# A change to a kernel

A Trainium2 kernel in raw Bass. Each change is traced through the code before it is run; then its result is given, and at the end why.

## The inputs

The reference program's inputs, by name, type and shape:

~~~text
x: float32 [2, 1024, 256]
itok_B_0_7: int32 [2]
itok_B_0_8: int32 [2]
itok_B_0_15: int32 [2]
L0_cond_weight: float32 [8, 256, 256]
L0_cond_bias: float32 [8, 256]
L1_cond_W1: float32 [10, 256, 64]
L1_cond_b1: float32 [10, 64]
L1_cond_W2: float32 [10, 64, 256]
L1_cond_b2: float32 [10, 256]
L1_cond_gamma: float32 [10, 256]
L1_cond_beta: float32 [10, 256]
L2_cond_fc1_w: float32 [1024, 256]
L2_cond_fc1_b: float32 [1024]
L2_cond_fc2_w: float32 [192, 1024]
L2_cond_fc2_b: float32 [192]
L2_cond_experts_w: float32 [16, 64, 1024]
L2_cond_experts_b: float32 [16, 64]
L3_cond_wi: float32 [1024, 256]
L3_cond_wo: float32 [256, 1024]
L3_cond_common_wi_a: float32 [16, 256]
L3_cond_common_wi_b: float32 [1024, 16]
L3_cond_common_wo_a: float32 [16, 1024]
L3_cond_common_wo_b: float32 [256, 16]
L3_cond_experts_wi_a: float32 [8, 16, 256]
L3_cond_experts_wi_b: float32 [8, 1024, 16]
L3_cond_experts_wo_a: float32 [8, 16, 1024]
L3_cond_experts_wo_b: float32 [8, 256, 16]
~~~

## The kernel

This version passes the check below. Parts that the changes do not touch are left out, as marked.

~~~python
from contextlib import ExitStack
import concourse.bass as bass
from concourse import mybir
ALU = mybir.AluOpType
ACT = mybir.ActivationFunctionType
F32 = mybir.dt.float32
F32R = mybir.dt.float32r
I32 = mybir.dt.int32
P = 128
ALPHA = 2.0
LN_EPS = 1e-5
RAW_SLOTS = 5
LOADS_AHEAD = 4
RES_SLOTS = 3
HID_SLOTS = 3
WARM_UP = 14
KEEP_WARM = 18, 10
RANK2 = 32
PHASES = [(2, 0), (2, 1), (3, 0), (2, 2), (3, 1), (2, 3), (3, 2), (3, 3)]
CHUNKS = 8
LAG = 2
def make_plan():
    w0_, fc1_0, fc1_1, fc2_0, fc2_1 = ((0, piece) for piece in ("w0", "fc1_0", "fc1_1", "fc2_0", "fc2_1"))
    plan = [("x_in", 0), ("w_plain", w0_), ("x_in_lo", 0), ("w_hi", w0_), ("w_lo", w0_), ("x_copy", 0), ("x_in", 1),
            ("l0", 0), ("x_in_lo", 1), ("x_copy", 1), ("bias", 0), ("w_adapt", 0), ("l0", 1), ("x1", 0), ("x1_hi", 0),
            ("x1_lo", 0), ("l1a", 0), ("x1", 1), ("h1", 0), ("w_plain", fc1_0), ("h1_lo", 0),
            ("l1b", 0), ("w_plain", fc1_1), ("x1_hi", 1), ("w_hi", fc1_0), ("w_lo", fc1_0), ("s", 0), ("ln_in", 0), ("w_hi", fc1_1), ("x1_lo", 1),
            ("w_plain", fc2_0), ("w_plain", fc2_1), ("ln_norm", 0), ("w_lo", fc1_1), ("w_hi", fc2_0), ("w_lo", fc2_0), ("x2_base", 0),
            ("ln_out", 0), ("x2", 0), ("x2_hi", 0), ("x2_lo", 0), ("w_hi", fc2_1), ("w_lo", fc2_1), ("l1a", 1)]
    extra = {}
    def put(at, name, arg):
        extra.setdefault(at, []).append((name, arg))
    def put_front(tile, first):
        for name, at in (("x_in", 0), ("x_in_lo", 0), ("x_copy", 0), ("l0", 2), ("x1", 2), ("x1_hi", 3), ("x1_lo", 4), ("l1a", 5),
                         ("h1", 5), ("h1_lo", 6), ("l1b", 6), ("s", 6), ("ln_in", 7), ("ln_norm", 8), ("x2_base", 8), ("ln_out", 9), ("x2", 10), ("x2_hi", 11),
                         ("x2_lo", 12)):
            put(first + at, name, tile)
    def put_merged(batch, first, step):
        for n, piece in enumerate(("wi_0", "wi_1", "wo_0", "wo_1")):
            put(first + step * n, "w_lora", (batch, piece))
            put(first + step * n + 1, "w_split", (batch, piece))
    for at, name in ((0, "h1"), (0, "h1_lo"), (2, "l1b"), (2, "s"), (3, "ln_in"), (4, "x2_base"), (4, "ln_norm"),
                     (5, "ln_out"), (5, "x2"), (6, "x2_hi"), (7, "x2_lo")):
        put(at, name, 1)
    put(7, "lora_a", 0)
    put(6, "bias", 1)
    put(9, "lora_b_wi", 0)
    put(10, "lora_b_wo", 0)
    for at, piece in ((7, "wi_0"), (8, "wi_1"), (9, "wo_0"), (10, "wo_1")):
        put(at, "w_turn", (0, piece))
    put_merged(0, 11, 1)
    for at, piece in ((5, "w0"), (18, "fc2_1")):
        put(at, "w_plain", (1, piece))
        put(at, "w_hi", (1, piece))
        put(at + 1, "w_lo", (1, piece))
    put(9, "w_adapt", 1)
    put_front(2, 11)
    put_front(3, 27)
    put(28, "lora_a", 1)
    put(30, "lora_b_wi", 1)
    put(32, "lora_b_wo", 1)
    put_merged(1, 41, 2)
    for ph, (layer, tile) in enumerate(PHASES):
        if layer == 3:
            put(CHUNKS * ph + CHUNKS + LAG, "out", tile)
    total = CHUNKS * len(PHASES)
    for g in range(total + LAG + 2):
        if g < total:
            plan.append(("up", g))
        if 1 <= g <= total:
            plan.append(("hid_lo", g - 1))
        if g >= LAG + 1 and (g - LAG - 1) % CHUNKS == CHUNKS - 1:
            plan.append(("res_lo", (g - LAG - 1) // CHUNKS))
        plan += extra.get(g, [])
        if LAG <= g < total + LAG:
            plan.append(("down", g - LAG))
            if (g - LAG) % CHUNKS == CHUNKS - 1:
                plan.append(("res", (g - LAG) // CHUNKS))
    return plan
PLAN = make_plan()
PAIR_STAGES = ("bias", "x_in", "w_plain", "l0", "l1a", "l1b", "ln_in", "ln_out", "lora_b_wi", "lora_b_wo",
               "w_turn", "w_lora", "out")
PAIR_NO = {stage: n for n, stage in enumerate(s for s in PLAN if s[0] in PAIR_STAGES)}
FIRST_UP = PLAN.index(("up", 0))
def make_areas():
    areas, last, count = {}, {}, [0, 0]
    for stage in PAIR_NO:
        early = (stage[0] in ("w_plain", "bias") or stage == ("l0", 0)) and PLAN.index(stage) < FIRST_UP
        area = 3 - count[1] % 2 if early else count[0] % 2
        count[early] += 1
        areas[stage] = (area, last.get(area))
        last[area] = stage
    return areas
AREAS = make_areas()
GELUS = [g for g in range(CHUNKS * len(PHASES)) if PHASES[g // CHUNKS][0] == 2]
PIECES = [arg for name, arg in PLAN if name in ("w_plain", "w_turn")]
PIECE_NO = {arg: n for n, arg in enumerate(PIECES)}
PLAIN = [arg for name, arg in PLAN if name == "w_plain"]
TURNED = [arg for name, arg in PLAN if name == "w_turn"]
MERGED = [arg for name, arg in PLAN if name == "w_lora"]
SLOT = {arg: RAW_SLOTS - 1 if arg[0] else n % (RAW_SLOTS - 1)
        for batch in range(2) for n, arg in enumerate(a for a in PIECES if a[0] == batch)}
SLOT_BEFORE = {arg: ([a for a in PIECES[:n] if SLOT[a] == SLOT[arg]] or [None])[-1] for n, arg in enumerate(PIECES)}
BY_POOL = [(0, piece) for piece in ("fc1_0", "fc1_1", "fc2_0", "fc2_1")]
BY_DVE = [arg for arg in PLAIN if arg not in BY_POOL]
def build(nc, x, subj_idx, lang_idx, exp_idx, w0, b0, w1, b1, w2, b2, gamma, beta, fc1_w, fc1_b, fc2_w, fc2_b,
          ex_w, ex_b, wi, wo, cwi_a, cwi_b, cwo_a, cwo_b, ewi_a, ewi_b, ewo_a, ewo_b, out):
    B, S, D = x.shape
    F = fc1_w.shape[0]
    A = w1.shape[2]
    SHARED = fc2_w.shape[0]
    R = cwi_a.shape[0]
    K = D // P
    TOKENS = 512
    TILES = B * S // TOKENS
    BLK = TOKENS // P
    HALF = F // 2
    assert K == 2 and F == CHUNKS * P and 2 * A == P and D - SHARED == A and 2 * R == RANK2 and TILES == 4
    PER_BATCH = TILES // B
# ... lines 120 to 122 left out
    with ExitStack() as ctx:
        def sb(name, shape, dt=F32):
            return ctx.enter_context(nc.sbuf_tensor(name, shape, dt))
        def sem(name):
            return ctx.enter_context(nc.semaphore(name))
# ... lines 128 to 140 left out
        lb_raw = sb("lb_raw", [P, 2, CHUNKS + K, R])
        lb_rep = sb("lb_rep", [P, CHUNKS + K, 3, 2, R])
        lb = sb("lb", [3 * RANK2, F + D], F32R)
        bias_raw = [sb(f"bias_raw{b}", [10 + 9 * (b == 0), P]) for b in range(B)]
        bias = sb("bias", [P, 9 + 10 * B])
        idx = sb("idx", [1, 3 * B], I32)
        ident = sb("ident", [P, P])
# ... lines 148 to 163 left out
        pairs = ctx.enter_context(nc.psum_tensor("pairs", [P, 2, 1024], F32))
        hid_ps = ctx.enter_context(nc.psum_tensor("hid_ps", [P, 2, TOKENS], F32))
        acc = ctx.enter_context(nc.psum_tensor("acc", [P, K, TOKENS], F32))
        subj_loaded = sem("subj_loaded")
        idx_loaded = sem("idx_loaded")
        x_loaded = [sem(f"x_loaded{t}") for t in range(TILES)]
        raw_loaded = [sem(f"raw_loaded{r}") for r in range(RAW_SLOTS)]
        bias_loaded = [sem(f"bias_loaded{b}") for b in range(B)]
        rest_loaded = [sem(f"rest_loaded{b}") for b in range(B)]
        adapt_loaded = [sem(f"adapt_loaded{b}") for b in range(B)]
        lora_loaded = [sem(f"lora_loaded{b}") for b in range(B)]
        out_stored = sem("out_stored")
        pair_full = sem("pair_full")
        up_done = sem("up_done")
        down_done = sem("down_done")
        acc_full = sem("acc_full")
        ident_zero = sem("ident_zero")
        ident_ready = sem("ident_ready")
        mhalf_ready = sem("mhalf_ready")
        bias_ready = sem("bias_ready")
        plain_hi, plain_lo = sem("plain_hi"), sem("plain_lo")
        plain_copied, pool_lo = sem("plain_copied"), sem("pool_lo")
        adapt_hi, adapt_lo = sem("adapt_hi"), sem("adapt_lo")
# ... lines 187 to 190 left out
        lb_copied = sem("lb_copied")
        lb_hi, lb_lo = sem("lb_hi"), sem("lb_lo")
        x_hi, x_lo = sem("x_hi"), sem("x_lo")
        out_first = sem("out_first")
        l0_first = sem("l0_first")
        x_full = sem("x_full")
        x1_full = sem("x1_full")
        x1_hi, x1_lo = sem("x1_hi"), sem("x1_lo")
        h1_full, h1_hi_s, h1_lo_s = sem("h1_full"), sem("h1_hi_s"), sem("h1_lo_s")
        s_full = sem("s_full")
# ... lines 201 to 209 left out
        out_copied = sem("out_copied")
        def bias_fc1(j):
            return bias[:, j:j + 1]
        def bias_of(b, what, c=0):
            first = 9 + 10 * b + {"b0": 0, "b1": 2, "b2": 3, "gamma": 5, "beta": 7, "fc2_1": 9}[what]
            return bias[:, first + c:first + c + 1]
        def bias_fc2(b, c):
            return bias[:, 8:9] if c == 0 else bias_of(b, "fc2_1")
        def pair(stage):
            area = AREAS[stage][0]
            if area < 2:
                return pairs[:, area]
            return (hid_ps if area == 2 else acc)[:].rearrange("p a n -> p (a n)")
# ... lines 223 to 225 left out
        LORA_LOADS = 16
        def plain_dest(name):
            if name == "w0":
                return w0_hi[:], w0_lo[:]
            what, n = name.split("_")
            n = int(n)
            if what == "fc1":
                return fc1_hi[:, :, n * HALF:(n + 1) * HALF], fc1_lo[:, :, n * HALF:(n + 1) * HALF]
            return fc2_hi[:, :, n * P:(n + 1) * P], fc2_lo[:, :, n * P:(n + 1) * P]
        def merged_dest(name):
            what, n = name.split("_")
            n = int(n)
            if what == "wi":
                return wi_hi[:, :, n * HALF:(n + 1) * HALF], wi_lo[:, :, n * HALF:(n + 1) * HALF]
            h = CHUNKS // 2
            return wo_hi[:, n * h:(n + 1) * h, :], wo_lo[:, n * h:(n + 1) * h, :]
        def shaped(flat, name):
            if name == "w0":
                return flat[:, 0:K * D].rearrange("p (k n) -> p k n", k=K)
            what = name[:3]
            if what in ("fc1", "wi_"):
                return flat.rearrange("p (k n) -> p k n", k=K)
            if what == "fc2":
                return flat.rearrange("p (j n) -> p j n", j=CHUNKS)
            return flat.rearrange("p (j n) -> p j n", j=CHUNKS // 2)
        def wait_plain(pe, piece):
            if piece in BY_POOL:
                pe.wait_ge(pool_lo, BY_POOL.index(piece) + 1)
            else:
                pe.wait_ge(plain_lo, BY_DVE.index(piece) + 1)
        def drained(pe, stage):
            if AREAS[stage][1] is None:
                return
            name, arg = AREAS[stage][1]
            if name == "bias":
                pe.wait_ge(bias_ready, arg + 1)
            elif name == "x_in":
                pe.wait_ge(x_full, K * (arg + 1))
            elif name == "w_plain":
                if arg in BY_POOL:
                    pe.wait_ge(plain_copied, BY_POOL.index(arg) + 1)
                else:
                    pe.wait_ge(plain_lo, BY_DVE.index(arg) + 1)
            elif name == "l0":
                pe.wait_ge(x1_full, K * (arg + 1))
            elif name == "l1a":
                pe.wait_ge(h1_full, arg + 1)
            elif name == "l1b":
                pe.wait_ge(s_full, K * (arg + 1))
            elif name == "ln_in":
                pe.wait_ge(norm_ready, BLK * (arg + 1))
            elif name == "ln_out":
                pe.wait_ge(x2_full, K * (arg + 1))
            elif name == "lora_b_wi":
                pe.wait_ge(lb_lo, 2 * arg + 1)
            elif name == "lora_b_wo":
                pe.wait_ge(lb_lo, 2 * arg + 2)
            elif name == "w_turn":
                pe.wait_ge(turned, TURNED.index(arg) + 1)
            elif name == "w_lora":
                pe.wait_ge(summed, MERGED.index(arg) + 1)
            else:
                pe.wait_ge(out_copied, K * (layer3_before[phase_of[(3, arg)]] + 1))
        def rows_of(table, i, first, rows):
            return rows[first:first + K, :], table[bass.ds(i, 1)].rearrange("a (r p) -> (a r) p", p=P)
        def bias_loads_first(q, lang, subj, b):
            done, rows, at = bias_loaded[b], bias_raw[b], 9 * (b == 0)
            q.dma_start(*rows_of(b0, subj, at, rows)).then_inc(done, 16)
            for first, table in ((3, b2), (5, gamma), (7, beta)):
                q.dma_start(*rows_of(table, lang, at + first, rows)).then_inc(done, 16)
        def shared_bias_loads(q, done, rows, at):
            if at:
                q.dma_start(rows[0:CHUNKS, :], fc1_b.rearrange("(r p) -> r p", p=P)).then_inc(done, 16)
                q.dma_start(rows[CHUNKS:CHUNKS + 1, :], fc2_b[0:P].rearrange("(r p) -> r p", p=P)).then_inc(done, 16)
            q.dma_start(rows[at + 9:at + 10, 0:SHARED - P],
                        fc2_b[P:SHARED].rearrange("(r p) -> r p", r=1)).then_inc(done, 16)
        def half_row_loads(q, lang, expert, b):
            done, rows, at = rest_loaded[b], bias_raw[b], 9 * (b == 0)
            for half in range(2):
                q.dma_start(rows[at + 2:at + 3, half * A:(half + 1) * A], b1[bass.ds(lang, 1)]).then_inc(done, 16)
            q.dma_start(rows[at + 9:at + 10, SHARED - P:P], ex_b[bass.ds(expert, 1)]).then_inc(done, 16)
        FIRST_LOADS, REST_LOADS = 4, [6, 4]
        def adapt_loads(q, lang, b):
            q.dma_start(w1_raw[:], w1[bass.ds(lang, 1)].rearrange("a (k p) n -> p (a k) n", p=P)).then_inc(adapt_loaded[b], 16)
            for half in range(2):
                q.dma_start(w2_raw[half * A:(half + 1) * A, :],
                            w2[bass.ds(lang, 1)].rearrange("a p n -> (a p) n")).then_inc(adapt_loaded[b], 16)
        def lora_loads(q, b, own, a_wi, a_wo, b_wi, b_wo):
            for rep in range(3):
                r = rep * RANK2 + own * R
                q.dma_start(la_raw[r:r + R, 0:D], a_wi).then_inc(lora_loaded[b], 16)
                q.dma_start(la_raw[r:r + R, D:D + F], a_wo).then_inc(lora_loaded[b], 16)
            q.dma_start(lb_raw[:, own, 0:CHUNKS, :], b_wi.rearrange("(p j) r -> p j r", j=CHUNKS)).then_inc(lora_loaded[b], 16)
            q.dma_start(lb_raw[:, own, CHUNKS:CHUNKS + K, :], b_wo.rearrange("(p j) r -> p j r", j=K)).then_inc(lora_loaded[b], 16)
        def common_lora_loads(q, b):
            lora_loads(q, b, 0, cwi_a, cwo_a, cwi_b, cwo_b)
        block = ctx.enter_context(nc.Block())
        @block.sync
        def _(sp):
            def load_x(t):
                if t >= 2:
                    sp.wait_ge(pair_full, PAIR_NO[("ln_out", t - 2)] + 1)
                sp.dma_start(x_tok[:, t % 2], x_rows[t * TOKENS:(t + 1) * TOKENS, :].rearrange(
                    "(p k) d -> p k d", k=BLK)).then_inc(x_loaded[t], 16)
            def load_piece(n):
                b, name = PIECES[n]
                slot, done = raw[:, SLOT[PIECES[n]]], raw_loaded[SLOT[PIECES[n]]]
                old = SLOT_BEFORE[PIECES[n]]
                if old:
                    sp.wait_ge(pair_full, PAIR_NO[("w_plain", old)] + 1)
                what, _, half = name.partition("_")
                if name == "w0":
                    sp.dma_start(slot[:, 0:K * D].rearrange("p (c h) -> p c h", c=K),
                                 w0[bass.ds(subj[b], 1)].rearrange("a (c p) h -> p (a c) h", p=P)).then_inc(done, 16)
                elif what in ("fc1", "wi"):
                    source = (fc1_w if what == "fc1" else wi)[int(half) * HALF:(int(half) + 1) * HALF, :]
                    sp.dma_start(slot.rearrange("p (c h) -> p c h", c=CHUNKS // 2),
                                 source.rearrange("(c p) h -> p c h", p=P)).then_inc(done, 16)
                elif name == "fc2_0":
                    sp.dma_start(slot, fc2_w[0:P, :]).then_inc(done, 16)
                elif name == "fc2_1":
                    sp.dma_start(slot[0:SHARED - P], fc2_w[P:SHARED, :]).then_inc(done, 16)
                    sp.dma_start(slot[SHARED - P:P],
                                 ex_w[bass.ds(expert[b], 1)].rearrange("a p h -> (a p) h")).then_inc(done, 16)
                else:
                    sp.dma_start(slot.rearrange("p (c f) -> p c f", c=K),
                                 wo[:, int(half) * HALF:(int(half) + 1) * HALF].rearrange(
                                     "(c p) f -> p c f", p=P)).then_inc(done, 16)
            def load_lora(b):
                if b:
                    sp.wait_ge(la_hi, b)
                    sp.wait_ge(la_lo, b)
                    sp.wait_ge(lb_copied, 2 * b)
                common_lora_loads(sp, b)
                for_wi, for_wo, b_wi, b_wo = (t[bass.ds(subj[b], 1)].rearrange("a r d -> (a r) d")
                                              for t in (ewi_a, ewo_a, ewi_b, ewo_b))
                lora_loads(sp, b, 1, for_wi, for_wo, b_wi, b_wo)
# ... lines 363 to 367 left out
            sp.wait_ge(subj_loaded, 16)
            subj[0] = sp.value_load(idx[0:1, 0:1], min_val=0, max_val=w0.shape[0] - 1)
            load_piece(0)
            load_x(1)
            sp.wait_ge(idx_loaded, 32)
            lang = [sp.value_load(idx[0:1, B:B + 1], min_val=0, max_val=w1.shape[0] - 1)]
            bias_loads_first(sp, lang[0], subj[0], 0)
            adapt_loads(sp, lang[0], 0)
            load_piece(1)
            load_piece(2)
# ... lines 378 to 385 left out
            for name, arg in PLAN:
                if name in ("w_plain", "w_turn") and LOADS_AHEAD < PIECE_NO[arg] + LOADS_AHEAD < len(PIECES):
                    load_piece(PIECE_NO[arg] + LOADS_AHEAD)
                elif (name, arg) == ("up", 0):
                    bias_loads_first(sp, lang[1], subj[1], 1)
                    shared_bias_loads(sp, rest_loaded[1], bias_raw[1], 0)
                    half_row_loads(sp, lang[1], expert[1], 1)
                elif name == "ln_out" and arg + 2 < TILES:
# ... lines 394 to 399 left out
                elif name == "out":
                    n = layer3_before[phase_of[(3, arg)]]
                    rows = out_rows[arg * TOKENS:(arg + 1) * TOKENS, :].rearrange("(p i) d -> p i d", i=BLK)
                    for k in range(K):
                        sp.wait_ge(out_copied, K * n + k + 1)
                        sp.dma_start(rows[:, :, k * P:(k + 1) * P], out_tok[:, :, k * P:(k + 1) * P]).then_inc(out_stored, 16)
            sp.wait_ge(out_stored, 16 * K * TILES)
        @block.tensor
        def _(pe):
            mm = nc.tensor.matmul
            def exact(dst, w_hi, w_lo, a_hi, a_lo, start, stop):
                mm(dst, w_hi, a_hi, start=start, stop=False)
                mm(dst, w_hi, a_lo, start=False, stop=False)
                return mm(dst, w_lo, a_hi, start=False, stop=stop)
            def turn(dst, source):
                return nc.tensor.transpose(dst, source, ident[0:source.shape[0], 0:source.shape[0]])
            pe.wait_ge(ident_ready, 1)
            for n in range(WARM_UP):
                turn(acc[:, 0, 0:P], ident[:])
            for stage in PLAN:
                name, arg = stage
                if name in PAIR_STAGES:
                    drained(pe, stage)
                    dst = pair(stage)
                if name == "bias":
                    pe.wait_ge(bias_loaded[arg], 16 * FIRST_LOADS)
                    pe.wait_ge(rest_loaded[arg], 16 * REST_LOADS[arg])
                    turn(dst[:, 0:bias_raw[arg].shape[0]], bias_raw[arg][:]).then_inc(pair_full, 1)
                elif name == "x_in":
                    pe.wait_ge(x_loaded[arg], 16)
                    for k in range(K):
                        for i in range(BLK):
                            last = turn(dst[:, k * TOKENS + i * P:k * TOKENS + (i + 1) * P],
                                        x_tok[:, arg % 2, i, k * P:(k + 1) * P])
                    last.then_inc(pair_full, 1)
                elif name in ("w_plain", "w_turn"):
                    b, piece = arg
                    n = PIECE_NO[arg]
# ... lines 438 to 474 left out
                elif name == "l0":
                    s = arg % RES_SLOTS
                    wait_plain(pe, (arg // PER_BATCH, "w0"))
                    for k in range(K):
                        pe.wait_ge(x_lo, K * arg + k + 1)
                        for c in range(K):
                            last = exact(dst[:, c * TOKENS:(c + 1) * TOKENS], w0_hi[:, k, c * P:(c + 1) * P],
                                         w0_lo[:, k, c * P:(c + 1) * P], res_hi[:, s, k], res_lo[:, s, k],
                                         k == 0, k == K - 1)
                            if k == K - 1 and c == 0:
                                last.then_inc(l0_first, 1)
                    last.then_inc(pair_full, 1)
                elif name == "l1a":
                    s = arg % RES_SLOTS
# ... lines 489 to 495 left out
                elif name == "l1b":
# ... lines 497 to 501 left out
                    for c in range(K):
                        last = mm(dst[:, c * TOKENS:(c + 1) * TOKENS], w2_both[0:A, c * P:(c + 1) * P], h1_lo[:],
                                  start=False, stop=True)
                    last.then_inc(pair_full, 1)
                elif name == "ln_in":
                    pe.wait_ge(s_full, K * (arg + 1))
                    for i in range(BLK):
                        for k in range(K):
                            last = turn(dst[:, i * D + k * P:i * D + (k + 1) * P], xt[:, arg % 2, k, i * P:(i + 1) * P])
                    last.then_inc(pair_full, 1)
                elif name == "ln_out":
                    if arg == 0:
                        for n in range(KEEP_WARM[0]):
                            turn(dst[:, 0:P], ident[:])
                    for i in range(BLK):
                        pe.wait_ge(norm_ready, BLK * arg + i + 1)
                        for k in range(K):
                            last = turn(dst[:, k * TOKENS + i * P:k * TOKENS + (i + 1) * P],
                                        x_tok[:, arg % 2, i, k * P:(k + 1) * P])
                    last.then_inc(pair_full, 1)
                elif name == "out":
                    for k in range(K):
                        pe.wait_ge(res_full, K * phase_of[(3, arg)] + k + 1)
                        for i in range(BLK):
                            last = turn(dst[:, k * TOKENS + i * P:k * TOKENS + (i + 1) * P],
                                        res[:, arg % RES_SLOTS, k, i * P:(i + 1) * P])
                        if k == 0:
                            last.then_inc(out_first, 1)
                    last.then_inc(pair_full, 1)
                elif name == "up":
                    ph, j = divmod(arg, CHUNKS)
# ... lines 533 to 535 left out
                    if arg == 0:
                        pe.wait_ge(plain_copied, BY_POOL.index((0, "fc2_0")) + 1)
                        for n in range(KEEP_WARM[1]):
                            turn(hid_ps[:, 1, 0:P], ident[:])
                    if arg >= 2 and arg - 2 in GELUS:
                        pe.wait_ge(hid_full, GELUS.index(arg - 2) + 1)
                    elif arg >= 2:
                        pe.wait_ge(hid_lo_s, arg - 1)
                    if j % (CHUNKS // 2) == 0:
                        half = j // (CHUNKS // 2)
                        if layer == 2:
                            wait_plain(pe, (0, f"fc1_{half}"))
                        else:
                            pe.wait_ge(merged_lo, MERGED.index((b, f"wi_{half}")) + 1)
                    w_hi, w_lo = (fc1_hi, fc1_lo) if layer == 2 else (wi_hi, wi_lo)
                    for k in range(K):
# ... lines 552 to 558 left out
                elif name == "down":
# ... lines 560 to 567 left out
                    else:
                        if j % (CHUNKS // 2) == 0:
                            pe.wait_ge(merged_lo, MERGED.index((b, f"wo_{j // (CHUNKS // 2)}")) + 1)
                        w_hi, w_lo = wo_hi, wo_lo
                    pe.wait_ge(hid_lo_s, arg + 1)
# ... lines 573 to 581 left out
        def _(act):
            fn = nc.scalar.activation
            act.wait_ge(mhalf_ready, 1)
            fn(table_warm[:], mhalf[:, 0:1], ACT.Gelu)
            for stage in PLAN:
                name, arg = stage
                if name in PAIR_STAGES and name not in ("w_plain", "l0", "l1a", "l1b", "ln_in", "ln_out", "w_lora", "out"):
                    source = pair(stage)
                    act.wait_ge(pair_full, PAIR_NO[stage] + 1)
                if name == "bias":
                    first, n = (0, 19) if arg == 0 else (19, 10)
                    fn(bias[:, first:first + n], source[:, 0:n], ACT.Copy).then_inc(bias_ready, 1)
                elif name == "x_in":
                    s = arg % RES_SLOTS
                    if arg >= RES_SLOTS:
                        act.wait_ge(pair_full, PAIR_NO[("out", arg - RES_SLOTS)] + 1)
                    for k in range(K):
                        fn(res_hi[:, s, k], source[:, k * TOKENS:(k + 1) * TOKENS], ACT.Copy).then_inc(x_hi, 1)
                elif name == "x_copy":
                    source = pair(("x_in", arg))
                    if arg >= 2:
                        act.wait_ge(pair_full, PAIR_NO[("ln_in", arg - 2)] + 1)
                    for k in range(K):
                        act.wait_ge(x_lo, K * arg + k + 1)
                        fn(xt[:, arg % 2, k], source[:, k * TOKENS:(k + 1) * TOKENS], ACT.Copy).then_inc(x_full, 1)
                elif name == "w_hi":
                    b, piece = arg
                    source = pair(("w_plain", arg))
                    act.wait_ge(pair_full, PAIR_NO[("w_plain", arg)] + 1)
                    if piece == "w0" and b:
                        act.wait_ge(pair_full, PAIR_NO[("l0", b * PER_BATCH - 1)] + 1)
                    if piece == "fc2_1" and b:
                        act.wait_ge(down_done, CHUNKS * (phase_of[(2, b * PER_BATCH - 1)] + 1))
                    high = fn(plain_dest(piece)[0], shaped(source, piece), ACT.Copy)
                    if arg in BY_DVE:
# ... lines 617 to 674 left out
                elif name == "up":
# ... lines 676 to 681 left out
                    if layer == 2:
                        n = GELUS.index(arg)
                        fn(dst, hid_ps[:, arg % 2], ACT.Gelu, bias=bias_fc1(j)).then_inc(hid_hi_s, 1)
                        if n >= 2:
                            act.wait_ge(hid_lo_s, GELUS[n - 2] + 1)
                        fn(hid[:, n % 2], hid_ps[:, arg % 2], ACT.Gelu, bias=bias_fc1(j)).then_inc(hid_full, 1)
                    else:
                        fn(dst, hid_ps[:, arg % 2], ACT.Relu).then_inc(hid_hi_s, 1)
                elif name == "res":
                    layer, t = PHASES[arg]
                    if layer == 2:
                        act.wait_ge(res_full, K * (arg + 1))
                        fn(res_hi[:, t % RES_SLOTS], res[:, t % RES_SLOTS], ACT.Copy).then_inc(x3_hi, 1)
                elif name == "out":
                    n = layer3_before[phase_of[(3, arg)]]
                    if n:
                        act.wait_ge(out_stored, 16 * K * n)
                    for k in range(K):
                        if k == 0:
                            act.wait_ge(out_first, n + 1)
                        else:
                            act.wait_ge(pair_full, PAIR_NO[stage] + 1)
                        fn(out_tok[:, :, k * P:(k + 1) * P],
                           pair(stage)[:, k * TOKENS:(k + 1) * TOKENS].rearrange("p (i d) -> p i d", i=BLK),
                           ACT.Copy).then_inc(out_copied, 1)
        @block.vector
        def _(dve):
            v = nc.vector
            def subtract_high(lo, whole, hi):
                return v.tensor_tensor(lo, whole, hi.bitcast(F32), ALU.subtract)
            for stage in PLAN:
# ... lines 713 to 715 left out
                if name == "w_lo" and arg in BY_DVE:
                    source = pair(("w_plain", arg))
                    dve.wait_ge(plain_hi, BY_DVE.index(arg) + 1)
                    hi, lo = plain_dest(arg[1])
                    subtract_high(lo, shaped(source, arg[1]), hi).then_inc(plain_lo, 1)
                elif name == "x_in_lo":
                    s = arg % RES_SLOTS
                    source = pair(("x_in", arg))
                    for k in range(K):
                        dve.wait_ge(x_hi, K * arg + k + 1)
                        subtract_high(res_lo[:, s, k], source[:, k * TOKENS:(k + 1) * TOKENS], res_hi[:, s, k]).then_inc(x_lo, 1)
                elif name == "x1":
                    b, s = arg // PER_BATCH, arg % RES_SLOTS
                    source = pair(("l0", arg))
                    dve.wait_ge(bias_ready, b + 1)
                    for k in range(K):
                        if k == 0:
                            dve.wait_ge(l0_first, arg + 1)
                        else:
                            dve.wait_ge(pair_full, PAIR_NO[("l0", arg)] + 1)
                        dve.wait_ge(x_full, K * arg + k + 1)
                        v.scalar_tensor_tensor(out=res[:, s, k], in0=source[:, k * TOKENS:(k + 1) * TOKENS],
                                               scalar=bias_of(b, "b0", k), in1=xt[:, arg % 2, k], op0=ALU.add,
                                               op1=ALU.add).then_inc(x1_full, 1)
                elif name == "x1_lo":
                    s = arg % RES_SLOTS
                    for k in range(K):
                        dve.wait_ge(x1_hi, K * arg + k + 1)
                        subtract_high(res_lo[:, s, k], res[:, s, k], res_hi[:, s, k]).then_inc(x1_lo, 1)
                elif name == "h1_lo":
                    dve.wait_ge(h1_full, arg + 1)
                    subtract_high(h1_lo[:], h1[:], h1_hi[0:A]).then_inc(h1_lo_s, 1)
                elif name == "s":
                    b, s = arg // PER_BATCH, arg % RES_SLOTS
                    source = pair(("l1b", arg))
                    dve.wait_ge(pair_full, PAIR_NO[("l1b", arg)] + 1)
                    for k in range(K):
                        v.scalar_tensor_tensor(out=xt[:, arg % 2, k], in0=source[:, k * TOKENS:(k + 1) * TOKENS],
                                               scalar=bias_of(b, "b2", k), in1=res[:, s, k], op0=ALU.add,
                                               op1=ALU.add).then_inc(s_full, 1)
                elif name == "ln_in":
                    dve.wait_ge(pair_full, PAIR_NO[stage] + 1)
                    if arg:
                        dve.wait_ge(rstd_ready, arg)
                    done = (2 * BLK + 1) * arg
                    for i in range(BLK):
                        v.bn_stats(stats[:, i, :], source[:, i * D:(i + 1) * D]).then_inc(stat_step, 1)
                    dve.wait_ge(stat_step, done + BLK)
                    for i in range(BLK):
                        v.bn_aggr(mv[:, i, :], stats[:, i, :]).then_inc(stat_step, 1)
                    dve.wait_ge(stat_step, done + 2 * BLK)
                    v.tensor_scalar(var_eps[:], mv[:, :, 1], LN_EPS, None, ALU.add).then_inc(stat_step, 1)
                elif name == "ln_norm":
                    dve.wait_ge(rstd_ready, arg + 1)
                    ps = pair(("ln_in", arg))
                    for i in range(BLK):
                        v.tensor_scalar(x_tok[:, arg % 2, i, :], ps[:, i * D:(i + 1) * D], mv[:, i, 0:1],
                                        rstd[:, i:i + 1], ALU.subtract, ALU.mult).then_inc(norm_ready, 1)
                elif name == "x2":
                    s = arg % RES_SLOTS
                    source = pair(("ln_out", arg))
                    dve.wait_ge(pair_full, PAIR_NO[("ln_out", arg)] + 1)
                    for k in range(K):
                        dve.wait_ge(base_ready, K * arg + k + 1)
                        v.scalar_tensor_tensor(out=res[:, s, k], in0=source[:, k * TOKENS:(k + 1) * TOKENS],
                                               scalar=bias_of(arg // PER_BATCH, "gamma", k), in1=res[:, s, k],
# ... lines 782 to 856 left out
            def subtract_high(lo, whole, hi):
                return g.tensor_tensor(lo, whole, hi.bitcast(F32), ALU.subtract)
# ... lines 859 to 882 left out
_INS = ['x', 'itok_B_0_7', 'itok_B_0_8', 'itok_B_0_15', 'L0_cond_weight', 'L0_cond_bias', 'L1_cond_W1', 'L1_cond_b1',
# ... lines 884 to 887 left out
def kernel(**inputs):
# ... lines 889 to 894 left out
    for name in _INS:
        a = _np.ascontiguousarray(inputs[name])
        arrays[f"in_{name}_dram"] = a
        args.append(nc.dram_tensor(f"in_{name}_dram", a.shape, _mybir.dt.from_np(a.dtype), kind="ExternalInput").ap())
    args.append(nc.dram_tensor("out_0_dram", inputs["x"].shape, _mybir.dt.float32, kind="ExternalOutput").ap())
# ... lines 900 to 903 left out
~~~

## The check

Each version is built for the chip and then run in the instruction-level simulator with its race detector on. The run must end, and the outputs must be finite and agree with the reference within bounds. A version can fail by a data race, a semaphore race, a deadlock, NaN or inf, wrong values, a read of memory that it has not written, or a refusal by the build. The simulator fills memory that was never written with NaN and refuses most reads of bytes that still belong to an earlier tile.

## Change 1, to the kernel above

~~~diff
--- before.py
+++ after.py
@@ -13,8 +13,8 @@
 LOADS_AHEAD = 4
 RES_SLOTS = 3
 HID_SLOTS = 3
-WARM_UP = 14
-KEEP_WARM = 18, 10
+WARM_UP = 8
+KEEP_WARM = 9, 5
 RANK2 = 32
 PHASES = [(2, 0), (2, 1), (3, 0), (2, 2), (3, 1), (2, 3), (3, 2), (3, 3)]
 CHUNKS = 8
@@ -22,7 +22,7 @@
 def make_plan():
     w0_, fc1_0, fc1_1, fc2_0, fc2_1 = ((0, piece) for piece in ("w0", "fc1_0", "fc1_1", "fc2_0", "fc2_1"))
     plan = [("x_in", 0), ("w_plain", w0_), ("x_in_lo", 0), ("w_hi", w0_), ("w_lo", w0_), ("x_copy", 0), ("x_in", 1),
-            ("l0", 0), ("x_in_lo", 1), ("x_copy", 1), ("bias", 0), ("w_adapt", 0), ("l0", 1), ("x1", 0), ("x1_hi", 0),
+            ("b0", 0), ("l0", 0), ("x_in_lo", 1), ("x_copy", 1), ("bias", 0), ("w_adapt", 0), ("l0", 1), ("x1", 0), ("x1_hi", 0),
             ("x1_lo", 0), ("l1a", 0), ("x1", 1), ("h1", 0), ("w_plain", fc1_0), ("h1_lo", 0),
             ("l1b", 0), ("w_plain", fc1_1), ("x1_hi", 1), ("w_hi", fc1_0), ("w_lo", fc1_0), ("s", 0), ("ln_in", 0), ("w_hi", fc1_1), ("x1_lo", 1),
             ("w_plain", fc2_0), ("w_plain", fc2_1), ("ln_norm", 0), ("w_lo", fc1_1), ("w_hi", fc2_0), ("w_lo", fc2_0), ("x2_base", 0),
@@ -43,6 +43,7 @@
                      (5, "ln_out"), (5, "x2"), (6, "x2_hi"), (7, "x2_lo")):
         put(at, name, 1)
     put(7, "lora_a", 0)
+    put(6, "b0", 1)
     put(6, "bias", 1)
     put(9, "lora_b_wi", 0)
     put(10, "lora_b_wo", 0)
@@ -78,14 +79,15 @@
                 plan.append(("res", (g - LAG) // CHUNKS))
     return plan
 PLAN = make_plan()
-PAIR_STAGES = ("bias", "x_in", "w_plain", "l0", "l1a", "l1b", "ln_in", "ln_out", "lora_b_wi", "lora_b_wo",
+PAIR_STAGES = ("b0", "bias", "x_in", "w_plain", "l0", "l1a", "l1b", "ln_in", "ln_out", "lora_b_wi", "lora_b_wo",
                "w_turn", "w_lora", "out")
 PAIR_NO = {stage: n for n, stage in enumerate(s for s in PLAN if s[0] in PAIR_STAGES)}
+HALF_NO = {stage: n for n, stage in enumerate(s for s in PLAN if s[0] in ("x_in", "l0", "l1b", "ln_in", "out"))}
 FIRST_UP = PLAN.index(("up", 0))
 def make_areas():
     areas, last, count = {}, {}, [0, 0]
     for stage in PAIR_NO:
-        early = (stage[0] in ("w_plain", "bias") or stage == ("l0", 0)) and PLAN.index(stage) < FIRST_UP
+        early = (stage[0] in ("w_plain", "b0", "bias") or stage == ("l0", 0)) and PLAN.index(stage) < FIRST_UP
         area = 3 - count[1] % 2 if early else count[0] % 2
         count[early] += 1
         areas[stage] = (area, last.get(area))
@@ -141,7 +143,8 @@
         lb_raw = sb("lb_raw", [P, 2, CHUNKS + K, R])
         lb_rep = sb("lb_rep", [P, CHUNKS + K, 3, 2, R])
         lb = sb("lb", [3 * RANK2, F + D], F32R)
-        bias_raw = [sb(f"bias_raw{b}", [10 + 9 * (b == 0), P]) for b in range(B)]
+        b0_raw = sb("b0_raw", [K, B, P])
+        bias_raw = [sb(f"bias_raw{b}", [8 + 9 * (b == 0), P]) for b in range(B)]
         bias = sb("bias", [P, 9 + 10 * B])
         idx = sb("idx", [1, 3 * B], I32)
         ident = sb("ident", [P, P])
@@ -169,17 +172,20 @@
         x_loaded = [sem(f"x_loaded{t}") for t in range(TILES)]
         raw_loaded = [sem(f"raw_loaded{r}") for r in range(RAW_SLOTS)]
         bias_loaded = [sem(f"bias_loaded{b}") for b in range(B)]
+        b0_loaded = [sem(f"b0_loaded{b}") for b in range(B)]
         rest_loaded = [sem(f"rest_loaded{b}") for b in range(B)]
         adapt_loaded = [sem(f"adapt_loaded{b}") for b in range(B)]
         lora_loaded = [sem(f"lora_loaded{b}") for b in range(B)]
         out_stored = sem("out_stored")
         pair_full = sem("pair_full")
+        half_full = sem("half_full")
         up_done = sem("up_done")
         down_done = sem("down_done")
         acc_full = sem("acc_full")
         ident_zero = sem("ident_zero")
         ident_ready = sem("ident_ready")
         mhalf_ready = sem("mhalf_ready")
+        b0_ready = sem("b0_ready")
         bias_ready = sem("bias_ready")
         plain_hi, plain_lo = sem("plain_hi"), sem("plain_lo")
         plain_copied, pool_lo = sem("plain_copied"), sem("pool_lo")
@@ -191,8 +197,6 @@
         lb_copied = sem("lb_copied")
         lb_hi, lb_lo = sem("lb_hi"), sem("lb_lo")
         x_hi, x_lo = sem("x_hi"), sem("x_lo")
-        out_first = sem("out_first")
-        l0_first = sem("l0_first")
         x_full = sem("x_full")
         x1_full = sem("x1_full")
         x1_hi, x1_lo = sem("x1_hi"), sem("x1_lo")
@@ -210,9 +214,9 @@
         out_copied = sem("out_copied")
         def bias_fc1(j):
             return bias[:, j:j + 1]
-        def bias_of(b, what, c=0):
-            first = 9 + 10 * b + {"b0": 0, "b1": 2, "b2": 3, "gamma": 5, "beta": 7, "fc2_1": 9}[what]
-            return bias[:, first + c:first + c + 1]
+        def bias_of(b, what, c=0, n=1):
+            first = 9 + 10 * b + {"b1": 0, "b2": 1, "gamma": 3, "beta": 5, "fc2_1": 7, "b0": 8}[what]
+            return bias[:, first + c:first + c + n]
         def bias_fc2(b, c):
             return bias[:, 8:9] if c == 0 else bias_of(b, "fc2_1")
         def pair(stage):
@@ -248,6 +252,11 @@
             if what == "fc2":
                 return flat.rearrange("p (j n) -> p j n", j=CHUNKS)
             return flat.rearrange("p (j n) -> p j n", j=CHUNKS // 2)
+        def wait_bank(engine, stage, half):
+            if half == 0:
+                engine.wait_ge(half_full, HALF_NO[stage] + 1)
+            else:
+                engine.wait_ge(pair_full, PAIR_NO[stage] + 1)
         def wait_plain(pe, piece):
             if piece in BY_POOL:
                 pe.wait_ge(pool_lo, BY_POOL.index(piece) + 1)
@@ -257,7 +266,9 @@
             if AREAS[stage][1] is None:
                 return
             name, arg = AREAS[stage][1]
-            if name == "bias":
+            if name == "b0":
+                pe.wait_ge(b0_ready, arg + 1)
+            elif name == "bias":
                 pe.wait_ge(bias_ready, arg + 1)
             elif name == "x_in":
                 pe.wait_ge(x_full, K * (arg + 1))
@@ -288,23 +299,24 @@
                 pe.wait_ge(out_copied, K * (layer3_before[phase_of[(3, arg)]] + 1))
         def rows_of(table, i, first, rows):
             return rows[first:first + K, :], table[bass.ds(i, 1)].rearrange("a (r p) -> (a r) p", p=P)
-        def bias_loads_first(q, lang, subj, b):
+        def b0_load(q, subj, b):
+            q.dma_start(b0_raw[:, b, :], b0[bass.ds(subj, 1)].rearrange("a (r p) -> (a r) p", p=P)).then_inc(b0_loaded[b], 16)
+        def bias_loads_first(q, lang, b):
             done, rows, at = bias_loaded[b], bias_raw[b], 9 * (b == 0)
-            q.dma_start(*rows_of(b0, subj, at, rows)).then_inc(done, 16)
-            for first, table in ((3, b2), (5, gamma), (7, beta)):
+            for first, table in ((1, b2), (3, gamma), (5, beta)):
                 q.dma_start(*rows_of(table, lang, at + first, rows)).then_inc(done, 16)
         def shared_bias_loads(q, done, rows, at):
             if at:
                 q.dma_start(rows[0:CHUNKS, :], fc1_b.rearrange("(r p) -> r p", p=P)).then_inc(done, 16)
                 q.dma_start(rows[CHUNKS:CHUNKS + 1, :], fc2_b[0:P].rearrange("(r p) -> r p", p=P)).then_inc(done, 16)
-            q.dma_start(rows[at + 9:at + 10, 0:SHARED - P],
+            q.dma_start(rows[at + 7:at + 8, 0:SHARED - P],
                         fc2_b[P:SHARED].rearrange("(r p) -> r p", r=1)).then_inc(done, 16)
         def half_row_loads(q, lang, expert, b):
             done, rows, at = rest_loaded[b], bias_raw[b], 9 * (b == 0)
             for half in range(2):
-                q.dma_start(rows[at + 2:at + 3, half * A:(half + 1) * A], b1[bass.ds(lang, 1)]).then_inc(done, 16)
-            q.dma_start(rows[at + 9:at + 10, SHARED - P:P], ex_b[bass.ds(expert, 1)]).then_inc(done, 16)
-        FIRST_LOADS, REST_LOADS = 4, [6, 4]
+                q.dma_start(rows[at:at + 1, half * A:(half + 1) * A], b1[bass.ds(lang, 1)]).then_inc(done, 16)
+            q.dma_start(rows[at + 7:at + 8, SHARED - P:P], ex_b[bass.ds(expert, 1)]).then_inc(done, 16)
+        FIRST_LOADS, REST_LOADS = 3, [6, 4]
         def adapt_loads(q, lang, b):
             q.dma_start(w1_raw[:], w1[bass.ds(lang, 1)].rearrange("a (k p) n -> p (a k) n", p=P)).then_inc(adapt_loaded[b], 16)
             for half in range(2):
@@ -368,10 +380,11 @@
             sp.wait_ge(subj_loaded, 16)
             subj[0] = sp.value_load(idx[0:1, 0:1], min_val=0, max_val=w0.shape[0] - 1)
             load_piece(0)
+            b0_load(sp, subj[0], 0)
             load_x(1)
             sp.wait_ge(idx_loaded, 32)
             lang = [sp.value_load(idx[0:1, B:B + 1], min_val=0, max_val=w1.shape[0] - 1)]
-            bias_loads_first(sp, lang[0], subj[0], 0)
+            bias_loads_first(sp, lang[0], 0)
             adapt_loads(sp, lang[0], 0)
             load_piece(1)
             load_piece(2)
@@ -387,7 +400,8 @@
                 if name in ("w_plain", "w_turn") and LOADS_AHEAD < PIECE_NO[arg] + LOADS_AHEAD < len(PIECES):
                     load_piece(PIECE_NO[arg] + LOADS_AHEAD)
                 elif (name, arg) == ("up", 0):
-                    bias_loads_first(sp, lang[1], subj[1], 1)
+                    b0_load(sp, subj[1], 1)
+                    bias_loads_first(sp, lang[1], 1)
                     shared_bias_loads(sp, rest_loaded[1], bias_raw[1], 0)
                     half_row_loads(sp, lang[1], expert[1], 1)
                 elif name == "ln_out" and arg + 2 < TILES:
@@ -413,15 +427,20 @@
                 return mm(dst, w_lo, a_hi, start=False, stop=stop)
             def turn(dst, source):
                 return nc.tensor.transpose(dst, source, ident[0:source.shape[0], 0:source.shape[0]])
+            def keep_busy(bank):
+                mm(bank[:, 0:P], ident[:], ident[:], start=True, stop=True)
             pe.wait_ge(ident_ready, 1)
             for n in range(WARM_UP):
-                turn(acc[:, 0, 0:P], ident[:])
+                keep_busy(acc[:, 0])
             for stage in PLAN:
                 name, arg = stage
                 if name in PAIR_STAGES:
                     drained(pe, stage)
                     dst = pair(stage)
-                if name == "bias":
+                if name == "b0":
+                    pe.wait_ge(b0_loaded[arg], 16)
+                    turn(dst[:, 0:K], b0_raw[:, arg, :]).then_inc(pair_full, 1)
+                elif name == "bias":
                     pe.wait_ge(bias_loaded[arg], 16 * FIRST_LOADS)
                     pe.wait_ge(rest_loaded[arg], 16 * REST_LOADS[arg])
                     turn(dst[:, 0:bias_raw[arg].shape[0]], bias_raw[arg][:]).then_inc(pair_full, 1)
@@ -431,6 +450,8 @@
                         for i in range(BLK):
                             last = turn(dst[:, k * TOKENS + i * P:k * TOKENS + (i + 1) * P],
                                         x_tok[:, arg % 2, i, k * P:(k + 1) * P])
+                        if k == 0:
+                            last.then_inc(half_full, 1)
                     last.then_inc(pair_full, 1)
                 elif name in ("w_plain", "w_turn"):
                     b, piece = arg
@@ -482,7 +503,7 @@
                                          w0_lo[:, k, c * P:(c + 1) * P], res_hi[:, s, k], res_lo[:, s, k],
                                          k == 0, k == K - 1)
                             if k == K - 1 and c == 0:
-                                last.then_inc(l0_first, 1)
+                                last.then_inc(half_full, 1)
                     last.then_inc(pair_full, 1)
                 elif name == "l1a":
                     s = arg % RES_SLOTS
@@ -502,17 +523,21 @@
                     for c in range(K):
                         last = mm(dst[:, c * TOKENS:(c + 1) * TOKENS], w2_both[0:A, c * P:(c + 1) * P], h1_lo[:],
                                   start=False, stop=True)
+                        if c == 0:
+                            last.then_inc(half_full, 1)
                     last.then_inc(pair_full, 1)
                 elif name == "ln_in":
-                    pe.wait_ge(s_full, K * (arg + 1))
-                    for i in range(BLK):
-                        for k in range(K):
+                    for k in range(K):
+                        pe.wait_ge(s_full, K * arg + k + 1)
+                        for i in range(BLK):
                             last = turn(dst[:, i * D + k * P:i * D + (k + 1) * P], xt[:, arg % 2, k, i * P:(i + 1) * P])
+                            if (k, i) == (K - 1, BLK // 2 - 1):
+                                last.then_inc(half_full, 1)
                     last.then_inc(pair_full, 1)
                 elif name == "ln_out":
                     if arg == 0:
                         for n in range(KEEP_WARM[0]):
-                            turn(dst[:, 0:P], ident[:])
+                            keep_busy(dst)
                     for i in range(BLK):
                         pe.wait_ge(norm_ready, BLK * arg + i + 1)
                         for k in range(K):
@@ -526,7 +551,7 @@
                             last = turn(dst[:, k * TOKENS + i * P:k * TOKENS + (i + 1) * P],
                                         res[:, arg % RES_SLOTS, k, i * P:(i + 1) * P])
                         if k == 0:
-                            last.then_inc(out_first, 1)
+                            last.then_inc(half_full, 1)
                     last.then_inc(pair_full, 1)
                 elif name == "up":
                     ph, j = divmod(arg, CHUNKS)
@@ -536,7 +561,7 @@
                     if arg == 0:
                         pe.wait_ge(plain_copied, BY_POOL.index((0, "fc2_0")) + 1)
                         for n in range(KEEP_WARM[1]):
-                            turn(hid_ps[:, 1, 0:P], ident[:])
+                            keep_busy(hid_ps[:, 1])
                     if arg >= 2 and arg - 2 in GELUS:
                         pe.wait_ge(hid_full, GELUS.index(arg - 2) + 1)
                     elif arg >= 2:
@@ -585,17 +610,21 @@
             fn(table_warm[:], mhalf[:, 0:1], ACT.Gelu)
             for stage in PLAN:
                 name, arg = stage
-                if name in PAIR_STAGES and name not in ("w_plain", "l0", "l1a", "l1b", "ln_in", "ln_out", "w_lora", "out"):
+                if name in PAIR_STAGES and name not in ("x_in", "w_plain", "l0", "l1a", "l1b", "ln_in", "ln_out", "w_lora", "out"):
                     source = pair(stage)
                     act.wait_ge(pair_full, PAIR_NO[stage] + 1)
-                if name == "bias":
-                    first, n = (0, 19) if arg == 0 else (19, 10)
+                if name == "b0":
+                    fn(bias_of(arg, "b0", 0, K), source[:, 0:K], ACT.Copy).then_inc(b0_ready, 1)
+                elif name == "bias":
+                    first, n = (0, 17) if arg == 0 else (19, 8)
                     fn(bias[:, first:first + n], source[:, 0:n], ACT.Copy).then_inc(bias_ready, 1)
                 elif name == "x_in":
                     s = arg % RES_SLOTS
                     if arg >= RES_SLOTS:
                         act.wait_ge(pair_full, PAIR_NO[("out", arg - RES_SLOTS)] + 1)
-                    for k in range(K):
+                    source = pair(stage)
+                    for k in range(K):
+                        wait_bank(act, stage, k)
                         fn(res_hi[:, s, k], source[:, k * TOKENS:(k + 1) * TOKENS], ACT.Copy).then_inc(x_hi, 1)
                 elif name == "x_copy":
                     source = pair(("x_in", arg))
@@ -697,10 +726,7 @@
                     if n:
                         act.wait_ge(out_stored, 16 * K * n)
                     for k in range(K):
-                        if k == 0:
-                            act.wait_ge(out_first, n + 1)
-                        else:
-                            act.wait_ge(pair_full, PAIR_NO[stage] + 1)
+                        wait_bank(act, stage, k)
                         fn(out_tok[:, :, k * P:(k + 1) * P],
                            pair(stage)[:, k * TOKENS:(k + 1) * TOKENS].rearrange("p (i d) -> p i d", i=BLK),
                            ACT.Copy).then_inc(out_copied, 1)
@@ -727,12 +753,9 @@
                 elif name == "x1":
                     b, s = arg // PER_BATCH, arg % RES_SLOTS
                     source = pair(("l0", arg))
-                    dve.wait_ge(bias_ready, b + 1)
-                    for k in range(K):
-                        if k == 0:
-                            dve.wait_ge(l0_first, arg + 1)
-                        else:
-                            dve.wait_ge(pair_full, PAIR_NO[("l0", arg)] + 1)
+                    dve.wait_ge(b0_ready, b + 1)
+                    for k in range(K):
+                        wait_bank(dve, ("l0", arg), k)
                         dve.wait_ge(x_full, K * arg + k + 1)
                         v.scalar_tensor_tensor(out=res[:, s, k], in0=source[:, k * TOKENS:(k + 1) * TOKENS],
                                                scalar=bias_of(b, "b0", k), in1=xt[:, arg % 2, k], op0=ALU.add,
@@ -748,17 +771,17 @@
                 elif name == "s":
                     b, s = arg // PER_BATCH, arg % RES_SLOTS
                     source = pair(("l1b", arg))
-                    dve.wait_ge(pair_full, PAIR_NO[("l1b", arg)] + 1)
-                    for k in range(K):
+                    for k in range(K):
+                        wait_bank(dve, ("l1b", arg), k)
                         v.scalar_tensor_tensor(out=xt[:, arg % 2, k], in0=source[:, k * TOKENS:(k + 1) * TOKENS],
                                                scalar=bias_of(b, "b2", k), in1=res[:, s, k], op0=ALU.add,
                                                op1=ALU.add).then_inc(s_full, 1)
                 elif name == "ln_in":
-                    dve.wait_ge(pair_full, PAIR_NO[stage] + 1)
                     if arg:
                         dve.wait_ge(rstd_ready, arg)
                     done = (2 * BLK + 1) * arg
                     for i in range(BLK):
+                        wait_bank(dve, stage, 2 * i // BLK)
                         v.bn_stats(stats[:, i, :], source[:, i * D:(i + 1) * D]).then_inc(stat_step, 1)
                     dve.wait_ge(stat_step, done + BLK)
                     for i in range(BLK):
~~~

### Trace

1. Hunks in order.
 - `WARM_UP` goes from 14 to 8 and `KEEP_WARM` from (18, 10) to (9, 5).
 - PLAN gains `("b0", 0)` before `("l0", 0)`, and `put(6, "b0", 1)`.
 - `PAIR_STAGES` gains "b0", `HALF_NO` is new, and `early` admits "b0". `PAIR_STAGES` and `early` set the PSUM areas.
 - `b0_raw` [2, B, 128] is new, and `bias_raw` shrinks from 19/10 to 17/8 rows.
 - Semaphores: `b0_loaded`, `half_full`, `b0_ready` are added; `out_first`, `l0_first` are removed.
 - `bias_of` has new columns, `wait_bank` is new, and `drained` gains a b0 branch.
 - Loads: `b0_load` is new, row offsets move, `FIRST_LOADS` is 3.
 - PE: `keep_busy` matmuls replace the idle transposes; there is a b0 stage; `half_full` increments appear in x_in, l0, l1b, ln_in and out; the ln_in loops are swapped.
 - ACT: b0 and bias copies, x_in by halves, out by halves.
 - DVE: x1, s and ln_in by halves. x1 waits `b0_ready` instead of `bias_ready`.

2. Bias columns. `bias_of` puts b1 at 0, b2 at 1-2, gamma at 3-4, beta at 5-6, fc2_1 at 7, b0 at 8-9, all plus 9 + 10b. For b=0 the bias copy writes columns 0-16 and b0 writes 17-18. For b=1 the bias copy writes 19-26 and b0 writes 27-28. The tensor has 29 columns. In `bias_raw0`, at=9 gives b1 row 9, b2 10-11, gamma 12-13, beta 14-15, fc2_1 row 16, which is the last of 17. For b=1 the rows are 0 to 7. `FIRST_LOADS` 3 matches the three tables, and the rest loads are 2+1+2+1=6 and 1+2+1=4. Every column has a writer.

3. Does b0 read loaded bytes? `b0_load` increments `b0_loaded[b]` by 16 in one DMA, and PE waits 16 on it. The transpose input is [2, 128] against `ident[0:2, 0:2]`, and its output is columns 0:2 of the area. ACT waits `pair_full` for the stage, then increments `b0_ready`. That chain closes.

4. `half_full` counts. `HALF_NO` numbers x_in, l0, l1b, ln_in and out in PLAN order, and PE walks PLAN in that order. The increments are: x_in at k == 0; l0 at k=1, c=0; l1b at c == 0 of the last loop; ln_in at (1, 1); out at k == 0. That is one each. None falls on the instruction that carries `pair_full`: x_in's last is k=1, l0's is c=1, ln_in's is (1, 3). TensorE matmuls complete in program order, as the Trainium skill's tensor engine page states, so value n+1 identifies stage n. No semaphore race follows.

5. Halves and banks. An area of 1024 fp32 is two banks of 512. x_in k=0 fills bank 0 and k=1 fills bank 1, so ACT reads bank 0 while PE writes bank 1. In ln_in, block i occupies columns 256i to 256i+255, so i=0,1 are bank 0. After (k=1, i=1) bank 0 is complete, and the remaining writes, i=2,3, go to bank 1. DVE waits `2 * i // BLK` = 0, 0, 1, 1. These agree. For ln_in k=0 the wait `s_full` 2·arg+1 covers the xt half it reads, since s issues k=0 first. Closed.

6. Area assignment. Is the early rotation still what the fixed waits assume? `area = 3 - count[1] % 2`.
 Before: w0→3, l0→2, bias→3, fc1_0→2, fc1_1→3, fc2_0→2, fc2_1→3.
 After: w0→3, b0→2, l0→3, bias→2, fc1_0→3, fc1_1→2, fc2_0→3, fc2_1→2.
 The count before FIRST_UP goes from seven to eight, so the last two swap. `pair` returns `hid_ps` for area 2 and `acc` for area 3. fc2_1 now sits in `hid_ps` and fc2_0 in `acc`. `drained` follows AREAS and adapts for pair stages, but "up" is not a pair stage.

7. The first up. Its printed wait is `pe.wait_ge(plain_copied, BY_POOL.index((0, "fc2_0")) + 1)`, that is 3, a line the diff does not alter. Before, fc2_0 was the last tenant of `hid_ps`, so 3 freed it. Now the last tenant is fc2_1, whose release is `plain_copied` 4. After the wait at 3, PE issues `keep_busy(hid_ps[:, 1])` five times, writing columns 0:128 of bank 1, then up 0 writes bank 0 and up 1 bank 1. The transposes of fc2_1 filled all 1024 columns, so both banks carry live data.

8. Does another wait order up 0 after the read of fc2_1? The reader is `("w_hi", fc2_1)` on ACT: `high = fn(plain_dest(piece)[0], shaped(source, piece), ACT.Copy)`, with whatever copy increments `plain_copied` in the left-out lines.
 PLAN puts it after x2_hi 0 and x2_lo 0. Between `("w_plain", fc2_1)` and up 0, PE's stages are ln_out 0 and l1a 1.
 ln_out waits `norm_ready`. l1a 1 is in late area 1 (x_in 0→0, x_in 1→1, l0 1→0, l1a 0→1, l1b 0→0, ln_in 0→1, ln_out 0→0, l1a 1→1), so its `drained` waits `norm_ready` 4. Neither concerns fc2_1.
 `wait_plain(pe, (0, "fc1_0"))` is `pool_lo` 1, which is earlier still.
 Lines 533 to 535 at the head of "up" are left out. They may wait for x2_lo, but x2_lo depends only on x2_hi, which ACT issues before w_hi fc2_1.
 up 2 waits `hid_full`, issued on ACT after that w_hi, but that is after up 0 and up 1 have written.

9. Consequence by timing. If a wait on x2_lo exists, DVE computes x2_lo while ACT starts the fc2_1 copies of 1024 columns, about 1 µs each by the Trainium skill's ScalarE rate of 0.83 ns per element. PE then writes the same banks with nothing between them. The Trainium skill's PSUM page says that a TensorE write and a ScalarE read in one bank and quadrant collide without arbitration. Even if the values survived, the accesses are unordered.

10. The `acc` side. down 0 takes `acc`, whose last early tenant is now fc2_0. `plain_copied` 3, waited on by PE in up 0, releases that area, so this side is safe.

11. x1 dropped `bias_ready`. The s stage on DVE reads b2 columns, formerly behind x1's wait. Now the order must come through h1 on ACT, l1a and l1b. Lines 617 to 674 hold h1, so whether it waits `bias_ready` is unseen. gamma and beta come later. This is a second possible race, undecided.

12. `keep_busy` operands: `ident` is fp32 [128, 128] for both, and the output is 128 fp32 columns of one bank, start and stop set. Legal. The warm-up writes `acc` bank 0, which has no earlier tenant. In ln_out it comes after `drained`, and the transposes there overwrite.

13. Weighing. Loads, columns, half counts and the new bank waits hold. The extra early b0 stage flips the parity of the 2/3 areas, while the wait before up 0 still names fc2_0. PE's writes into `hid_ps` then meet ACT's read of fc2_1 with no ordering on any printed line. The forecast is a data race on `hid_ps`, reported before any wrong value is compared.

Verdict before the run: it fails with a data race (chance of passing: 5 in 100).

### Result

The version failed with a data race.

~~~text
PsumBankConflict: PSUM bank conflict (core 0): Activation READ(hid_ps) and the earlier PE WRITE(hid_ps) both use PSUM bank 5, partitions 0-31, and nothing orders them: the earlier instruction is PE instruction #132 and engine Activation is only synchronized with PE instructions through #121.
Prior Instruction I-449 :  PE Matmult out=[dt.float32@hid_ps_set+512:[[1024, 128], [1, 128]]] in=[dt.float32@ident_set:[[128, 128], [1, 128]], dt.float32@ident_set:[[128, 128], [1, 128]]] start_tensor_calc=True stop_tensor_calc=True tile_size=(128, 128) tile_position=(0, 0) 
Current Instruction I-1811 : ACT Activation wait:S[pair_full]>=14 out=[dt.float32r@fc2_hi_set+128:[[2048, 128], [256, 8], [1, 128]]] in=[dt.float32@hid_ps_set:[[1024, 128], [1, 1024]], 0, 1, 0] func=ActivationFunctionType.Copy 
~~~

## Trying a fix

Step 7 found it: the PE write at hid_ps+512, #132, is `keep_busy(hid_ps[:, 1])`; ACT's I-1811 is fc2_1's copy, and ACT is only synchronized with PE instructions through #121. Up 0 must wait for plain_copied 4, hid_ps's new last release; that also covers acc's 3.

~~~diff
--- before.py
+++ after.py
@@ -560,5 +560,5 @@
                     s = t % RES_SLOTS
                     if arg == 0:
-                        pe.wait_ge(plain_copied, BY_POOL.index((0, "fc2_0")) + 1)
+                        pe.wait_ge(plain_copied, BY_POOL.index((0, "fc2_1")) + 1)
                         for n in range(KEEP_WARM[1]):
                             keep_busy(hid_ps[:, 1])
~~~

With plain_copied at 4, PE writes `hid_ps` only after ACT has released fc2_1. PLAN places that copy before up 0, and x2_hi 0 needs only earlier PE stages, so no printed cycle deadlocks. The lost `bias_ready` wait in x1 remains a risk, but x1_hi likely runs on ACT after the bias copy, and DVE waits for x1_hi before s. A pass is likely. Chance of passing: 87 in 100.

The patched version passed the check.

The run confirms that the wait for fc2_1's release orders both `hid_ps` banks, and nothing hidden showed; it was not run on a chip. This cures the fault without excess order, since up 0 writes bytes that held fc2_1. In the kernel before the change, where fc2_1 stood in `acc`, that wait did not keep fc2_1's copy from overlapping the first up matmuls; now it does. The wait still names a piece by hand. The forecast guessed at the left-out x1_hi and x2_hi lines, and the line that increments `plain_copied` after ACT's copy of fc2_1 is left out too.

## Why change 1 failed

A user outside the area rotation must be ordered after the release of the last tenant of the area it takes, and a hand-written wait meant for that has to reach that release or something ordered after it. "up" is no pair stage and never calls `drained`, so AREAS cannot correct its wait. Before the change seven early stages left fc2_0 last in `hid_ps`, and 3 was enough.

A run on a chip could give wrong values: the matmul may overwrite fc2_1's columns before they are copied, or the accesses may overlap, which the Trainium skill's PSUM page calls a collision with wrong reads.

The trace in hindsight. Steps 6 and 7 decided it and hold: the parity swap, then the wait at 3 against a release at 4. Recounted: eight early stages, fc2_1 as pair stage 13, 29 bias columns, 17 and 8 rows, and l1a 1 waiting `norm_ready` 4 all hold.

Step 8 rests partly on left-out lines: that ACT issues x2_hi, and what the head of "up" waits for. The message settles that no unseen wait orders the pair. Step 9's overlap was conditional; in the simulator the PE write came first.

Step 11's dropped `bias_ready` wait stays dropped in the patched version, and the check raised no race there. Step 11 was too narrow in saying that the order must come through h1: DVE also waits for `x1_hi` in x1_lo, which PLAN puts before s, and that is a second path if ACT runs x1_hi after the bias copy. The x1_hi and h1 lines are left out, so the path that gives the order is not seen.

To carry over. When a stage is added to an alternating PSUM area rotation, recompute the last tenant of each area and compare it with every hand-written wait by which a user outside the rotation takes that area.
